# A change to a kernel

A Trainium2 kernel in Tile for eight cores. Each change is traced through the code before it is run; then its result is given, and at the end why.

## The inputs

From the reference program:

~~~python
kernel_name = 'mk_prb_d1_jaxref_r8_76b629'
~~~

The reference program's inputs, by name, type and shape, before any split over the cores:

~~~text
L0_attn_x: bfloat16 [16, 256, 128]
L0_attn_Wq: bfloat16 [128, 128]
L0_attn_bq: bfloat16 [128]
L0_attn_Wk: bfloat16 [128, 128]
L0_attn_bk: bfloat16 [128]
L0_attn_Wv: bfloat16 [128, 128]
L0_attn_bv: bfloat16 [128]
L0_attn_Wo: bfloat16 [128, 128]
L0_attn_bo: bfloat16 [128]
L0_attn_rel_emb: bfloat16 [32, 16]
L0_ffn_router_weight: bfloat16 [8, 128]
L0_ffn_router_bias: bfloat16 [8]
L0_ffn_gate_up_proj: bfloat16 [8, 512, 128]
L0_ffn_gate_up_proj_bias: bfloat16 [8, 512]
L0_ffn_down_proj: bfloat16 [8, 128, 256]
L0_ffn_down_proj_bias: bfloat16 [8, 128]
~~~

## The kernel

This version passes the check below.

~~~python
import math
from contextlib import ExitStack
import ml_dtypes
import numpy as np
import concourse.bass as bass
from concourse import mybir
from concourse.dve_ops import TENSOR_ADD_SAT
from concourse.libnrt import (
    TRN2_NUM_CORES_PER_NODE,
    PhysicalAddress,
    get_dma_mask_from_physical,
    logical_to_physical_core_id,
)
ACT = mybir.ActivationFunctionType
ALU = mybir.AluOpType
AX = mybir.AxisListType
F32 = mybir.dt.float32
BF = mybir.dt.bfloat16
H, HD, D, N, T = 16, 8, 128, 256, 512
E, I = 8, 256
SCALE = HD ** -0.5
ALPHA, LIMIT = 1.702, 7.0
SILU_CAP = ALPHA * LIMIT / (1.0 + math.exp(-ALPHA * LIMIT))
NEG = -1e30
EPS = 1e-5
LIFT = 75.0
SUM_MIN, SUM_MAX, BIAS_MAX = 1e-28, 1e36, 8.0
GOOD = 2 * (128 * 4 * H + 32 * H)
PLAIN = 8
ON_POOL = (7, 10, 13)
ONE_HEAD = {1: (0, 1), 3: (2, 3), 4: (4, 5), 6: (6,), 7: (7,)}
NCORES = 8
NODE = TRN2_NUM_CORES_PER_NODE
def input_shard_spec():
    return {"L0_attn_x": (("core_a", "core_b", "hbm"), None, None)}
def _one_hot():
    n = np.arange(N)
    large = 16 + (
        np.log(np.maximum(n, 1).astype(np.float32) / 16) / math.log(128 / 16) * 16
    ).astype(np.int32)
    bucket = np.where(n < 16, n, np.minimum(large, 31))
    table = np.zeros((32, 384), np.float32)
    table[bucket, 255 - n] = 1.0
    return table.astype(ml_dtypes.bfloat16)
def _constants():
    c = np.zeros((128, 780), np.float32)
    c[:, 0:128] = np.eye(128)
    c[:, 128:256] = np.eye(128)[:, ::-1]
    for r in range(128):
        h = r // 8
        c[r, 256 + 128 * (h // 8) + 64 + h % 8] = -1.0
    for r in range(64):
        c[r, 512 + r // 8] = 1.0
    for i in range(8):
        c[64 + i, 512 + i] = 1.0
        c[64 + i, 522:524] = 1.0
    for h in range(16):
        c[h, 524 + 128 * (h // 8) + 64 + h % 8] = 1.0
    return c.astype(ml_dtypes.bfloat16)
def _arms(arm):
    rank = arm.logical % NCORES
    base = arm.logical - rank
    phys = [
        logical_to_physical_core_id(base + r, arm.node_id_4, trn_type="TRN2")
        for r in range(NCORES)
    ]
    masks = [0] + [get_dma_mask_from_physical(phys[r], phys[0]) for r in range(1, NCORES)]
    return rank, phys, masks
def kernel(tc, ins, outs):
    nc = tc.nc
    pe, act, dve, pool = (
        mybir.EngineType.PE, mybir.EngineType.Activation, mybir.EngineType.DVE, mybir.EngineType.Pool,
    )
    x = ins["L0_attn_x"]
    xf = x[:, :, :].flatten_outer_dims()
    out = outs[0]
    gu = ins["L0_ffn_gate_up_proj"][:, :, :].flatten_outer_dims()
    dn = ins["L0_ffn_down_proj"][:, :, :].flatten_outer_dims()
    const_d = nc.inline_tensor(_constants(), name="constants")
    onehot_d = nc.inline_tensor(_one_hot(), name="rel_onehot")
    tz = nc.dram_tensor("rel_rows", [H, 384], BF)
    cd = nc.dram_tensor("combine_rows", [E, T], BF)
    def row(ap):
        return ap[:].rearrange("(o d) -> o d", o=1)
    with (
        tc.sbuf_pool(name="sb", bufs=1) as sb,
        tc.sbuf_pool(name="work", bufs=3) as wk,
        tc.psum_pool(name="psF", bufs=2) as psF,
        tc.psum_pool(name="psO", bufs=1) as psO,
        tc.psum_pool(name="psY", bufs=1) as psY,
        ExitStack() as late,
        tc.manual_schedule(engines={pe, act, dve, pool}),
    ):
        st = sb.tile([64, 128], BF, name="st")
        nc.vector.memset(st[:], 0.0)
        eps = sb.tile([128, 1], F32, name="eps")
        nc.vector.memset(eps[:], EPS)
        xt = sb.tile([128, 4, 128], BF, name="xt")
        nc.sync.dma_start(out=xt[:], in_=xf.rearrange("(p t) d -> p t d", t=4))
        rel = sb.tile([32, H], BF, name="rel")
        nc.gpsimd.dma_start(out=rel[:], in_=ins["L0_attn_rel_emb"][:, :])
        oneh = sb.tile([32, 384], BF, name="oneh")
        nc.scalar.dma_start(out=oneh[:], in_=onehot_d[:, :])
        con = sb.tile([128, 780], BF, name="con")
        nc.sync.dma_start(out=con[:], in_=const_d[:, :])
        wst = sb.tile([128, 4, 128], BF, name="wst")
        nc.sync.dma_start(out=wst[:, 0, :], in_=ins["L0_attn_Wq"][:, :])
        nc.sync.dma_start(out=wst[:, 1, :], in_=ins["L0_attn_Wk"][:, :])
        nc.sync.dma_start(out=st[41:42, :], in_=row(ins["L0_attn_bq"]))
        nc.sync.dma_start(out=st[42:43, :], in_=row(ins["L0_attn_bk"]))
        warm = sb.tile([128, 1], F32, name="warm")
        nc.scalar.activation(warm[:], eps[:], ACT.Sqrt)
        nc.gpsimd.dma_start(
            out=st[0:32, :],
            in_=ins["L0_ffn_gate_up_proj_bias"][:, :].rearrange("e (t p) -> (e t) p", p=128),
        )
        nc.gpsimd.dma_start(out=st[32:40, :], in_=ins["L0_ffn_router_weight"][:, :])
        nc.gpsimd.dma_start(out=st[40:41, :], in_=row(ins["L0_attn_bv"]))
        rb = sb.tile([128, E], BF, name="rb")
        nc.gpsimd.dma_start(out=rb[:], in_=row(ins["L0_ffn_router_bias"]).broadcast_to([128, E]))
        nc.gpsimd.dma_start(out=wst[:, 2, :], in_=ins["L0_attn_Wv"][:, :])
        nc.gpsimd.dma_start(out=wst[:, 3, :], in_=ins["L0_attn_Wo"][:, :])
        ident = con[:, 0:128]
        ones = sb.tile([1, 128], BF, name="ones")
        nc.vector.memset(ones[:], 1.0)
        zero = sb.tile([128, 1], BF, name="zero")
        nc.vector.memset(zero[:], 0.0)
        wp = sb.tile([128, 2, 2, 128], BF, name="wp")
        nc.vector.memset(wp[:], 0.0)
        va = sb.tile([128, 4, H, HD + 1], BF, name="va")
        nc.vector.memset(va[:, :, :, HD], 1.0)
        tsb = sb.tile([H, 384], BF, name="tsb")
        nc.vector.memset(tsb[:, 256:384], NEG)
        qT = sb.tile([128, 2, T], BF, name="qT")
        nc.vector.memset(qT[64:128], 0.0)
        pt = psF.tile([H, 384], F32, name="pt", tag="F")
        nc.tensor.matmul(pt[:], lhsT=rel[:], rhs=oneh[:], start=True, stop=True)
        nc.scalar.activation(tsb[:, 0:256], pt[:, 0:256], ACT.Copy, scale=SCALE)
        nc.sync.dma_start(out=tz[:, :], in_=tsb[:])
        guT = sb.tile([128, E * 2 * I], BF, name="guT")
        def load_gate_up(i):
            nc.sync.dma_start_transpose(
                out=guT[:, i * 1024:(i + 1) * 1024], in_=gu[i * 1024:(i + 1) * 1024, :]
            )
        load_gate_up(0)
        bt = sb.tile([128, H, 256], BF, name="bt")
        for h0, h1 in ((0, 2), (2, 8), (8, 16)):
            src = bass.AP(tensor=tz, offset=384 * h0, ap=[[1, 128], [384, h1 - h0], [1, 256]])
            nc.sync.dma_start(out=bt[:, h0:h1, :], in_=src)
        for i in range(1, 4):
            load_gate_up(i)
        db = sb.tile([E, 128], BF, name="db")
        nc.gpsimd.dma_start(out=db[:], in_=ins["L0_ffn_down_proj_bias"][:, :])
        bo = sb.tile([1, 128], BF, name="bo")
        nc.gpsimd.dma_start(out=bo[:], in_=row(ins["L0_attn_bo"]))
        every = sb.tile([128, NCORES, 4, 128], BF, name="every")
        nc.gpsimd.memset(every[:], 0.0)
        stats = sb.tile([128, 4, 6], F32, name="stats")
        mv = sb.tile([128, 4, 2], F32, name="mv")
        for t in range(4):
            nc.vector.bn_stats(stats[:, t, :], xt[:, t, :])
        for t in range(4):
            nc.vector.bn_aggr(mv[:, t, :], stats[:, t, :])
        rstd = sb.tile([128, 4], F32, name="rstd")
        nc.scalar.activation(rstd[:], mv[:, :, 1], ACT.Sqrt, bias=eps[:])
        nc.scalar.activation(warm[:], eps[:], ACT.Exp)
        nc.vector.reciprocal(rstd[:], rstd[:])
        xn = sb.tile([128, 4, 128], BF, name="xn")
        for t in range(4):
            nc.vector.tensor_scalar(
                xn[:, t, :], xt[:, t, :], mv[:, t, 0:1], rstd[:, t:t + 1], op0=ALU.subtract, op1=ALU.mult
            )
        wT = sb.tile([128, 4, 128], BF, name="wT")
        early = ExitStack()
        psP = early.enter_context(tc.psum_pool(name="psP", bufs=1))
        pw = psP.tile([128, 4, 128], BF, name="pw")
        pst = psO.tile([128, 2, 64], BF, name="pst", tag="O")
        for w in range(2):
            nc.tensor.transpose(pw[:, w, :], wst[:, w, :], ident)
        nc.vector.tensor_copy(wT[:, 0:2, :], pw[:, 0:2, :])
        nc.vector.tensor_copy(wp[:, :, :, 0:64], pw[:, 0:2, :].rearrange("p w (a c) -> p w a c", a=2))
        xnT = sb.tile([128, T], BF, name="xnT")
        px = psF.tile([128, T], BF, name="px", tag="F")
        for t in range(4):
            nc.tensor.transpose(px[:, t * 128:(t + 1) * 128], xn[:, t, :], ident)
        def tokens(b):
            nc.vector.tensor_copy(
                xnT[:, b * N:(b + 1) * N].rearrange("d (p t) -> d t p", t=4),
                px[:].rearrange("d (t p) -> d t p", t=4)[:, :, 64 * b:64 * b + 64],
            )
        tokens(0)
        nc.tensor.transpose(pst[:, 0, :], st[:], con[0:64, 0:64])
        nc.tensor.transpose(pst[0:64, 1, :], st[:, 64:128], con[0:64, 0:64])
        cols = sb.tile([128, 43], F32, name="cols")
        nc.vector.tensor_copy(cols[:], pst[:, 0, 0:43])
        mask = sb.tile([128, 12], F32, name="mask")
        nc.vector.tensor_copy(mask[:], con[:, 512:524])
        nc.vector.tensor_copy(mask[0:64, 8:12:2], pst[0:64, 0, 41:43])
        nc.vector.tensor_copy(mask[0:64, 9:12:2], pst[0:64, 1, 41:43])
        colb = sb.tile([128, 9], BF, name="colb")
        nc.vector.tensor_copy(colb[:], pst[:, 0, 32:41])
        tokens(1)
        tmx = sb.tile([H, 1], F32, name="tmx")
        nc.vector.tensor_reduce(tmx[:], tsb[:, 0:256], axis=AX.X, op=ALU.max)
        tmb = sb.tile([H, 1], BF, name="tmb")
        nc.vector.tensor_scalar(tmb[:], tmx[:], -1.0, None, op0=ALU.mult)
        qk = sb.tile([128, 2, T], BF, name="qk")
        kT = sb.tile([128, 2, T], BF, name="kT")
        km = sb.tile([128, 8, 2, T], BF, name="km")
        half = [slice(0, N), slice(N, T)]
        def packed(b):
            pqk = psF.tile([128, 2, N], F32, name="pqk", tag="F")
            for w in (1, 0):
                nc.tensor.matmul(pqk[:, w, :], lhsT=wT[:, w, :], rhs=xnT[:, half[b]], start=True, stop=True)
            for w in (1, 0):
                nc.scalar.activation(qk[:, w, half[b]], pqk[:, w, :], ACT.Identity, bias=cols[:, 41 + w:42 + w])
        def project(w, a, dst):
            nc.tensor.matmul(dst, lhsT=wp[:, w, a, :], rhs=xnT[:], start=True, stop=True)
        def project_out(w, a, src):
            r = 64 + 64 * w
            nc.scalar.activation(
                (qT, kT)[w][0:r, a, :], src[0:r], ACT.Identity, bias=mask[0:r, 8 + 2 * w + a:9 + 2 * w + a]
            )
        packed(0)
        pk0 = psP.tile([128, 512], F32, name="pk0")
        pq0 = psP.tile([128, 512], F32, name="pq0")
        project(1, 0, pk0[:])
        project(0, 0, pq0[:])
        project_out(1, 0, pk0[:])
        project_out(0, 0, pq0[:])
        for w in range(2, 4):
            nc.tensor.transpose(pw[:, w, :], wst[:, w, :], ident)
        pr = psF.tile([128, 5, E], F32, name="pr", tag="F")
        for a in range(2):
            nc.tensor.matmul(
                pr[:, 4, a:a + 1], lhsT=con[0:H, 524 + 128 * a:652 + 128 * a], rhs=tmb[:], start=True, stop=True
            )
        for t in range(4):
            nc.tensor.matmul(pr[:, t, :], lhsT=xnT[:, t * 128:(t + 1) * 128], rhs=colb[:, 0:8], start=True, stop=True)
        lg = sb.tile([128, 4, E], F32, name="lg")
        top = sb.tile([128, 4, 8], F32, name="top")
        sel = sb.tile([128, 4, E], F32, name="sel")
        le = sb.tile([128, 4, E], F32, name="le")
        ee = sb.tile([128, 4, E], F32, name="ee")
        es = sb.tile([128, 4], F32, name="es")
        cmb = sb.tile([128, 4, E], BF, name="cmb")
        kx = sb.tile([128, 2, T], BF, name="kx")
        pk = sb.tile([128, 2, T], BF, name="pk")
        top1 = sb.tile([128, T], BF, name="top1")
        def scan(j, b):
            op, init = ((ALU.max, NEG), (ALU.min, -NEG))[j]
            nc.vector.tensor_tensor_scan(
                kx[:, j, half[b]], zero[:].broadcast_to([128, N]), qk[:, 1, half[b]], init, op0=ALU.add, op1=op
            )
        def ends(b):
            c = half[b]
            nc.vector.tensor_tensor(pk[:, :, c], kx[:, :, c], qk[:, 0:1, c].broadcast_to([128, 2, N]), op=ALU.mult)
        def larger(b):
            c = half[b]
            nc.vector.tensor_tensor(top1[:, c], pk[:, 0, c], pk[:, 1, c], op=ALU.max)
        shifts = {}
        def shift_in(b, tiles):
            psh = psF.tile([128, 2, N], F32, name="psh", tag="F")
            for a in tiles:
                nc.tensor.matmul(
                    psh[:, a, :], lhsT=con[:, 256 + 128 * a:384 + 128 * a], rhs=top1[:, half[b]], start=True, stop=True
                )
            shifts[b] = psh
        def shift_out(b, tiles):
            psh = shifts[b]
            for a in tiles:
                nc.scalar.activation(
                    qT[64:72, a, half[b]], psh[64:72, a], ACT.Identity, bias=lb[64:72, a:a + 1]
                )
        def one_head(eng, i, a, b):
            c = half[b]
            if eng is nc.scalar:
                eng.activation(km[:, i, a, c], kT[:, a, c], ACT.Copy, scale=mask[:, i:i + 1])
            elif eng is nc.vector:
                eng.tensor_scalar(km[:, i, a, c], kT[:, a, c], mask[:, i:i + 1], None, op0=ALU.mult)
            else:
                eng.tensor_tensor(km[:, i, a, c], kT[:, a, c], mask[:, i:i + 1].broadcast_to([128, N]), op=ALU.mult)
        scan(0, 0)
        scan(1, 0)
        nc.vector.tensor_copy(wT[:, 2:4, :], pw[:, 2:4, :])
        pk1 = psP.tile([128, 512], F32, name="pk1")
        pq1 = psY.tile([128, 512], F32, name="pq1", tag="Y")
        project(1, 1, pk1[:])
        project(0, 1, pq1[:])
        project_out(1, 1, pk1[:])
        early.close()
        psS = late.enter_context(tc.psum_pool(name="psS", bufs=2, reuse_waits="tile"))
        ss = []
        for i in range(8):
            one_head(nc.gpsimd, i, 1, 0)
        good = sb.tile([128, 160], BF, name="good")
        nc.gpsimd.memset(good[:], 0.0)
        nc.gpsimd.tensor_scalar(good[0:32, 128:144], rel[:], -BIAS_MAX / SCALE, None, op0=ALU.is_ge)
        nc.gpsimd.tensor_scalar(good[0:32, 144:160], rel[:], BIAS_MAX / SCALE, None, op0=ALU.is_le)
        ends(0)
        lb = sb.tile([128, 2], F32, name="lb")
        nc.vector.tensor_scalar(lb[:], pr[:, 4, 0:2], LIFT, None, op0=ALU.add)
        one_head(nc.vector, 0, 0, 0)
        one_head(nc.vector, 1, 0, 0)
        larger(0)
        nc.vector.tensor_tensor(lg[:], pr[:, 0:4, :], rb[:].unsqueeze(1).broadcast_to([128, 4, E]), op=ALU.add)
        one_head(nc.vector, 2, 0, 0)
        for t in range(4):
            nc.vector.max(top[:, t, :], lg[:, t, :])
        eb = sb.tile([128, H, 128], BF, name="eb")
        def bias_factors(step):
            nc.scalar.activation(eb[:, 2 * step:2 * step + 2, :], bt[:, 2 * step:2 * step + 2, 127::-1], ACT.Exp)
        def biases(step, s, plain):
            for j in range(2):
                h = 2 * (step % 8) + j
                diag = bt[:, h:h + 1, 255:127:-1].broadcast_to([128, 2, 128])
                nc.tensor.matmul(
                    s[:, j, 0:256].rearrange("p (c q) -> p c q", c=2), lhsT=ident, rhs=diag,
                    start=plain, stop=not plain,
                )
                if plain:
                    nc.tensor.matmul(s[:, j, 256:384], lhsT=ident, rhs=bt[:, h, 127::-1], start=False, stop=False)
        def products(step, s, plain):
            q0 = step // 8 * N
            for j in range(2):
                h = 2 * (step % 8) + j
                a, i = h // 8, h % 8
                qv = qT[:, a, q0:q0 + N]
                for c in range(2):
                    dst = s[:, j, 0:128] if c == 0 else s[:, j, 256:384]
                    if plain:
                        nc.tensor.matmul(
                            dst, lhsT=km[:, i, a, q0:q0 + 128], rhs=qv[:, c * 128:c * 128 + 128], start=False, stop=False
                        )
                if not plain:
                    nc.tensor.matmul(
                        s[:, j, :].rearrange("p (c q) -> p c q", c=2)[:, :, 0:128], lhsT=km[:, i, a, q0:q0 + 128],
                        rhs=qv.rearrange("p (c q) -> p c q", c=2), start=True, stop=False,
                    )
                nc.tensor.matmul(
                    s[:, j, 128:256], lhsT=km[:, i, a, q0 + 128:q0 + N], rhs=qT[:, a, q0 + 128:q0 + N],
                    start=False, stop=plain,
                )
        def scores(step):
            ss.append(psS.tile([128, 2, 512], F32, name="s", tag="S"))
            for part in (biases, products) if step < PLAIN else (products, biases):
                part(step, ss[step], step < PLAIN)
        ss.append(psS.tile([128, 2, 512], F32, name="s", tag="S"))
        biases(0, ss[0], True)
        shift_in(0, (0,))
        shift_out(0, (0,))
        project_out(0, 1, pq1[:])
        nc.vector.tensor_tensor(le[:], lg[:], top[:, :, 0:1].broadcast_to([128, 4, E]), op=ALU.subtract)
        nc.vector.tensor_tensor(sel[:], lg[:], top[:, :, 3:4].broadcast_to([128, 4, E]), op=ALU.is_ge)
        products(0, ss[0], True)
        shift_in(0, (1,))
        pv = psO.tile([128, 4, 128], F32, name="pv", tag="O")
        for t in range(4):
            nc.tensor.matmul(pv[:, t, :], lhsT=xnT[:, t * 128:(t + 1) * 128], rhs=wT[:, 2, :], start=True, stop=True)
        nc.scalar.activation(ee[:], le[:], ACT.Exp)
        one_head(nc.vector, 3, 0, 0)
        nc.vector.tensor_copy(va[:, :, :, 0:HD], pv[:].rearrange("p t (h e) -> p t h e", h=H))
        nc.vector.tensor_tensor(ee[:], ee[:], sel[:], op=ALU.mult)
        one_head(nc.vector, 4, 0, 0)
        nc.vector.reduce_sum(es[:], ee[:], axis=AX.X)
        one_head(nc.vector, 5, 0, 0)
        nc.vector.reciprocal(es[:], es[:])
        one_head(nc.vector, 6, 0, 0)
        nc.vector.tensor_tensor(cmb[:], ee[:], es[:].unsqueeze(2).broadcast_to([128, 4, E]), op=ALU.mult)
        one_head(nc.vector, 7, 0, 0)
        scores(1)
        for i in range(8):
            one_head(nc.gpsimd, i, 1, 1)
        u1 = sb.tile([128, 16, T], BF, name="u1")
        sg = sb.tile([128, 16, T], BF, name="sg")
        gb = sb.tile([128, 32], F32, name="gb")
        ub = sb.tile([128, 32], F32, name="ub")
        nc.vector.tensor_scalar(ub[:], cols[:, 0:32], 1.0, None, op0=ALU.add)
        nc.vector.tensor_scalar(gb[:], cols[:, 0:32], ALPHA, None, op0=ALU.mult)
        ups = [(e, i) for e in range(E) for i in range(2)]
        def up(step):
            e, i = ups[step]
            pu = psF.tile([128, T], F32, name="pu", tag="F")
            col = e * 2 * I + I + i * 128
            nc.tensor.matmul(pu[:], lhsT=guT[:, col:col + 128], rhs=xnT[:], start=True, stop=True)
            jc = e * 4 + 2 + i
            nc.vector.custom_op(
                TENSOR_ADD_SAT, out=u1[:, step, :], in0=pu[:],
                in1=ub[:, jc:jc + 1].broadcast_to([128, T]), s0=LIMIT + 1.0, s1=1.0 - LIMIT,
            )
            nc.gpsimd.tensor_tensor(u1[:, step, :], u1[:, step, :], cb[:, ups[step][0], :], op=ALU.mult)
        pgs = {}
        def gate_products(pair):
            pg = psS.tile([128, 2, 512], F32, name="pg", tag="S")
            for k in range(2):
                e, i = ups[2 * pair + k]
                col = e * 2 * I + i * 128
                nc.tensor.matmul(pg[:, k, :], lhsT=guT[:, col:col + 128], rhs=xnT[:], start=True, stop=True)
            pgs[pair] = pg
        def gates(pair):
            pg = pgs[pair]
            for k in range(2):
                e, i = ups[2 * pair + k]
                jc = e * 4 + i
                nc.scalar.activation(
                    sg[:, 2 * pair + k, :], pg[:, k, :], ACT.Silu, bias=gb[:, jc:jc + 1], scale=ALPHA
                )
        cS = sb.tile([E, T], BF, name="cS")
        cT = sb.tile([E, T], BF, name="cT")
        cb = sb.tile([128, E, T], BF, name="cb")
        dnT = sb.tile([128, 2, E * 128], BF, name="dnT")
        def transposed(b, on):
            po = psF.tile([128, N], BF, name="po", tag="F")
            for t in range(2):
                nc.tensor.transpose(po[:, t * 128:(t + 1) * 128], on[:, t, :, :].rearrange("p h e -> p (h e)"), ident)
            nc.vector.tensor_copy(oT[:, half[b]], po[:])
        def rows(y):
            nc.tensor.matmul(
                y[:].rearrange("p t d -> p (t d)"), lhsT=ident, rhs=xt[:].rearrange("p t d -> p (t d)"),
                start=True, stop=False,
            )
            for t in range(4):
                nc.tensor.matmul(y[:, t, :], lhsT=cT[:, t:T:4], rhs=db[:], start=False, stop=False)
            for t in range(4):
                nc.tensor.matmul(y[:, t, :], lhsT=ones[:], rhs=brow[:], start=False, stop=False)
        def attended(y):
            for t in range(4):
                nc.tensor.matmul(y[:, t, :], lhsT=oT[:, t:T:4], rhs=wT[:, 3, :], start=False, stop=False)
        def normalised(b, o):
            nc.vector.tensor_scalar(ll[:, b], o[:, :, :, HD], 1e-30, None, op0=ALU.max)
            rl = wk.tile([128, 2, H], F32, name="rl", tag="rl")
            nc.vector.reciprocal(rl[:], ll[:, b])
            on = wk.tile([128, 2, H, HD], BF, name="on", tag="on")
            nc.vector.tensor_tensor(
                on[:], o[:, :, :, 0:HD], rl[:].unsqueeze(3).broadcast_to([128, 2, H, HD]), op=ALU.mult
            )
            return on
        def values(step, p, o):
            b = step // 8
            for j in range(2):
                h = 2 * (step % 8) + j
                v0, v1 = va[:, 2 * b, h, :], va[:, 2 * b + 1, h, :]
                nc.tensor.matmul(o[:, 0, h, :], lhsT=p[:, j, 0:128], rhs=v0, start=True, stop=True)
                nc.tensor.matmul(o[:, 1, h, :], lhsT=p[:, j, 256:384], rhs=v0, start=True, stop=False)
                nc.tensor.matmul(o[:, 1, h, :], lhsT=p[:, j, 128:256], rhs=v1, start=False, stop=True)
        oT = sb.tile([128, T], BF, name="oT")
        ll = sb.tile([128, 2, 2, H], F32, name="ll")
        y = None
        for step in range(16):
            b, hp = step // 8, step % 8
            p = wk.tile([128, 2, 384], BF, name="p", tag="P")
            nc.scalar.activation(p[:], ss[step][:, :, 0:384], ACT.Exp)
            if 6 <= step < 14:
                bias_factors(step - 6)
            if step >= PLAIN:
                nc.vector.tensor_tensor(
                    p[:, :, 256:384], p[:, :, 256:384], eb[:, 2 * hp:2 * hp + 2, :], op=ALU.mult
                )
            if step == 0:
                shift_out(0, (1,))
            if step == 2:
                packed(1)
            if step == 5:
                shift_out(1, (0, 1))
            for i in ONE_HEAD.get(step, ()):
                one_head(nc.scalar, i, 0, 1)
            if hp == 0:
                o = psO.tile([128, 2, H, HD + 1], F32, name="o", tag="O")
            if step == 4:
                shift_in(1, (0, 1))
            if step == 9:
                transposed(0, on)
            if step >= 2:
                up(step - 2)
            if step + 2 < 16:
                scores(step + 2)
            else:
                gate_products(step - 14)
            if step == 15:
                gates(0)
                gates(1)
            values(step, p, o)
            if step == 0:
                pc = psF.tile([E, T], BF, name="pc", tag="F")
                for t in range(4):
                    nc.tensor.transpose(pc[:, t * 128:(t + 1) * 128], cmb[:, t, :], ident)
                nc.vector.tensor_scalar(cS[:], pc[:], 1.0 / ALPHA, None, op0=ALU.mult)
                nc.sync.dma_start(out=cd[:, :], in_=cS[:])
                for j in range(2):
                    nc.sync.dma_start(
                        out=cb[:, 4 * j:4 * j + 4, :],
                        in_=bass.AP(tensor=cd, offset=4 * j * T, ap=[[0, 128], [T, 4], [1, T]]),
                    )
                nc.sync.dma_start_transpose(out=dnT[:], in_=dn)
                nc.vector.tensor_copy(cT[:], pc[:])
            if step == 2:
                scan(0, 1)
                scan(1, 1)
                ends(1)
                larger(1)
            if step == 1:
                pb = psF.tile([1, 128], F32, name="pb", tag="F")
                nc.tensor.matmul(pb[:], lhsT=colb[:, 8:9], rhs=wT[:, 3, :], start=True, stop=True)
                brow = sb.tile([1, 128], BF, name="brow")
                nc.vector.tensor_tensor(brow[:], pb[:], bo[:], op=ALU.add)
            if step == 2:
                y = psY.tile([128, 4, 128], F32, name="y", tag="Y")
                rows(y)
            if hp == 7:
                on = normalised(b, o)
                if b == 1:
                    up(14)
                    up(15)
                    transposed(1, on)
        def cap(step):
            nc.vector.tensor_scalar(sg[:, step, :], sg[:, step, :], SILU_CAP, None, op0=ALU.min)
        def down(step, y, pooled=()):
            e, i = ups[step]
            ac = wk.tile([128, T], BF, name="ac", tag="ac")
            eng = nc.gpsimd if step in pooled else nc.vector
            eng.tensor_tensor(ac[:], sg[:, step, :], u1[:, step, :], op=ALU.mult)
            for t in range(4):
                nc.tensor.matmul(
                    y[:, t, :], lhsT=ac[:, t:T:4], rhs=dnT[:, i, e * 128:(e + 1) * 128],
                    start=False, stop=(step == 15 and t == 3),
                )
        ls = ll[:].rearrange("p b t h -> p (b t h)")
        nc.gpsimd.tensor_scalar(good[:, 0:64], ls, SUM_MIN, None, op0=ALU.is_ge)
        nc.gpsimd.tensor_scalar(good[:, 64:128], ls, SUM_MAX, None, op0=ALU.is_le)
        total = sb.tile([1, 1], F32, name="total")
        bad = sb.tile([1, 1], mybir.dt.int32, name="bad")
        def counted():
            pn = psF.tile([1, 160], F32, name="pn", tag="F")
            nc.tensor.matmul(pn[:], lhsT=va[:, 0, 0, HD:HD + 1], rhs=good[:], start=True, stop=True)
            return pn
        def decided(pn):
            nc.vector.reduce_sum(total[:], pn[:], axis=AX.X)
            nc.vector.tensor_scalar(bad[:], total[:], GOOD - 0.5, None, op0=ALU.is_lt)
        def exact():
            nc.vector.memset(qT[64:72], 0.0)
            top2 = sb.tile([128, 2, 2, 2, 128], BF, name="top2")
            nc.vector.memset(top2[:], 0.0)
            for step in range(16):
                b, h0 = step // 8, 2 * (step % 8)
                a, q0 = h0 // 8, b * N
                s = psS.tile([128, 2, 512], F32, name="s", tag="S")
                for j in range(2):
                    h = h0 + j
                    for c in range(2):
                        nc.tensor.matmul(
                            s[:, j, c * 128:128 + 256 * c], lhsT=con[:, 128:256], rhs=bt[:, h, 128 - 128 * c:256],
                            start=True, stop=False,
                        )
                        nc.tensor.matmul(
                            s[:, j, c * 128:128 + 256 * c], lhsT=qT[:, a, q0 + c * 128:q0 + (c + 1) * 128],
                            rhs=km[:, h % 8, a, q0:q0 + (c + 1) * 128], start=False, stop=True,
                        )
                for c in range(2):
                    nc.vector.tensor_reduce(
                        top2[:, b, a, c, 64 + h0 % 8:66 + h0 % 8], s[:, :, c * 128:128 + 256 * c], axis=AX.X, op=ALU.max
                    )
            for b in range(2):
                for a in range(2):
                    pm = psF.tile([128, N], BF, name="pm", tag="F")
                    for c in range(2):
                        nc.tensor.transpose(pm[:, c * 128:(c + 1) * 128], top2[:, b, a, c, :], ident)
                    nc.scalar.activation(qT[64:72, a, half[b]], pm[64:72], ACT.Copy, scale=-1.0)
            for b in range(2):
                o = psO.tile([128, 2, H, HD + 1], F32, name="o", tag="O")
                for step in range(8 * b, 8 * b + 8):
                    s = psS.tile([128, 2, 512], F32, name="s", tag="S")
                    biases(step, s, True)
                    products(step, s, True)
                    p = wk.tile([128, 2, 384], BF, name="p", tag="P")
                    nc.scalar.activation(p[:], s[:, :, 0:384], ACT.Exp)
                    values(step, p, o)
                on = normalised(b, o)
                po = psF.tile([128, N], BF, name="po", tag="F")
                for t in range(2):
                    nc.tensor.transpose(po[:, t * 128:(t + 1) * 128], on[:, t, :, :].rearrange("p h e -> p (h e)"), ident)
                nc.scalar.copy(oT[:, half[b]], po[:])
            again = psO.tile([128, 4, 128], F32, name="again", tag="O")
            rows(again)
            attended(again)
            for step in range(16):
                down(step, again)
            result(again)
        cap(0)
        attended(y)
        for step in range(16):
            if step % 2 == 0 and step // 2 + 2 < 8:
                gate_products(step // 2 + 2)
                gates(step // 2 + 2)
            if step < 15:
                cap(step + 1)
            down(step, y, ON_POOL)
            if step == 10:
                pn = counted()
            if step == 12:
                decided(pn)
        mine = [sb.tile([128, 2, 128], BF, name=f"mine{k}") for k in range(2)]
        def result(y):
            nc.vector.tensor_copy(mine[0][:], y[:, 0:2])
            nc.scalar.copy(mine[1][:], y[:, 2:4])
        verdict = nc.values_load(bad[0:1, 0:1], engines=[pe, act, dve], min_val=0, max_val=1)
        result(y)
        with tc.If(verdict == 1):
            exact()
        with tc.collective(replica_groups=[list(range(NCORES))], shared_outs=[every[:]], sems=1) as cc:
            (recv,) = cc.sems
            for arm in tc.SwitchCoreId([mybir.EngineType.Pool], n=4 * NODE):
                rank, phys, masks = _arms(arm)
                if rank:
                    to = PhysicalAddress.from_phys(phys[0])
                    for k in range(2):
                        cc.remote_dma(
                            every[:, rank, 2 * k:2 * k + 2], mine[k][:], remote_sem=recv, pid=to.pnc,
                            routing_id=to.rid, dma_engine_mask=masks[rank],
                        )
                else:
                    cc.wait_entry_barrier(synchronizes=[every[:]])
                    cc.wait_inc(recv, 2 * sum(bin(k).count("1") for k in masks), acquire=[every[:]])
        of = out[:, :, :].flatten_outer_dims().rearrange("(r p t) d -> p r t d", p=128, t=4)
        for k in range(2):
            nc.scalar.dma_start(out=of[:, 0, 2 * k:2 * k + 2], in_=mine[k][:])
        nc.sync.dma_start(out=of[:, 1:NCORES], in_=every[:, 1:NCORES])
~~~

## The check

Each version is built for the chip and then run in the instruction-level simulator with its race detector on. The run must end, and the outputs must be finite and agree with the reference within bounds. A version can fail by a data race, a semaphore race, a deadlock, NaN or inf, wrong values, a read of memory that it has not written, or a refusal by the build. The simulator fills memory that was never written with NaN and refuses most reads of bytes that still belong to an earlier tile. Tile gives a tile its slot at its first write; tiles of one tag take their slots in the order in which the code first writes them, while other ready work may be reordered; a deadlock over slots is found when the kernel is built. The race detector takes semaphore waits and drains, with what follows from them, as order. Queue order serves between TensorE's matmuls and transposes, except in the row-tile case below; on another engine it does not order a compute instruction's write after an earlier compute instruction's read, whatever the distance. It also counts as data races, when nothing orders them, two engines on one PSUM bank and 32-partition quadrant, reads included; two matmuls from different row tiles of one tiling mode into one bank and quadrant; and two Pool instructions in which different Q7 cores both read or both write the same 16 partitions, the cores being counted from each operand's start partition. A wait on an engine's compute instruction covers its earlier compute instructions. Most reads of SBUF or PSUM bytes last written under another tensor's name are refused, padding included.

## Change 1, to the kernel above

~~~diff
--- before.py
+++ after.py
@@ -28,7 +28,7 @@
 GOOD = 2 * (128 * 4 * H + 32 * H)
 PLAIN = 8
 ON_POOL = (7, 10, 13)
-ONE_HEAD = {1: (0, 1), 3: (2, 3), 4: (4, 5), 6: (6,), 7: (7,)}
+ONE_HEAD = {1: (0, 1, 2, 3), 5: (4, 5), 6: (6, 7)}
 NCORES = 8
 NODE = TRN2_NUM_CORES_PER_NODE
 def input_shard_spec():
@@ -208,10 +208,14 @@
         kT = sb.tile([128, 2, T], BF, name="kT")
         km = sb.tile([128, 8, 2, T], BF, name="km")
         half = [slice(0, N), slice(N, T)]
-        def packed(b):
+        pqks = {}
+        def packed_products(b):
             pqk = psF.tile([128, 2, N], F32, name="pqk", tag="F")
             for w in (1, 0):
                 nc.tensor.matmul(pqk[:, w, :], lhsT=wT[:, w, :], rhs=xnT[:, half[b]], start=True, stop=True)
+            pqks[b] = pqk
+        def packed_out(b):
+            pqk = pqks[b]
             for w in (1, 0):
                 nc.scalar.activation(qk[:, w, half[b]], pqk[:, w, :], ACT.Identity, bias=cols[:, 41 + w:42 + w])
         def project(w, a, dst):
@@ -221,7 +225,8 @@
             nc.scalar.activation(
                 (qT, kT)[w][0:r, a, :], src[0:r], ACT.Identity, bias=mask[0:r, 8 + 2 * w + a:9 + 2 * w + a]
             )
-        packed(0)
+        packed_products(0)
+        packed_out(0)
         pk0 = psP.tile([128, 512], F32, name="pk0")
         pq0 = psP.tile([128, 512], F32, name="pq0")
         project(1, 0, pk0[:])
@@ -274,9 +279,7 @@
                 )
         def one_head(eng, i, a, b):
             c = half[b]
-            if eng is nc.scalar:
-                eng.activation(km[:, i, a, c], kT[:, a, c], ACT.Copy, scale=mask[:, i:i + 1])
-            elif eng is nc.vector:
+            if eng is nc.vector:
                 eng.tensor_scalar(km[:, i, a, c], kT[:, a, c], mask[:, i:i + 1], None, op0=ALU.mult)
             else:
                 eng.tensor_tensor(km[:, i, a, c], kT[:, a, c], mask[:, i:i + 1].broadcast_to([128, N]), op=ALU.mult)
@@ -354,11 +357,12 @@
         nc.vector.tensor_tensor(sel[:], lg[:], top[:, :, 3:4].broadcast_to([128, 4, E]), op=ALU.is_ge)
         products(0, ss[0], True)
         shift_in(0, (1,))
+        nc.scalar.activation(ee[:], le[:], ACT.Exp)
+        one_head(nc.vector, 3, 0, 0)
+        scores(1)
         pv = psO.tile([128, 4, 128], F32, name="pv", tag="O")
         for t in range(4):
             nc.tensor.matmul(pv[:, t, :], lhsT=xnT[:, t * 128:(t + 1) * 128], rhs=wT[:, 2, :], start=True, stop=True)
-        nc.scalar.activation(ee[:], le[:], ACT.Exp)
-        one_head(nc.vector, 3, 0, 0)
         nc.vector.tensor_copy(va[:, :, :, 0:HD], pv[:].rearrange("p t (h e) -> p t h e", h=H))
         nc.vector.tensor_tensor(ee[:], ee[:], sel[:], op=ALU.mult)
         one_head(nc.vector, 4, 0, 0)
@@ -368,7 +372,6 @@
         one_head(nc.vector, 6, 0, 0)
         nc.vector.tensor_tensor(cmb[:], ee[:], es[:].unsqueeze(2).broadcast_to([128, 4, E]), op=ALU.mult)
         one_head(nc.vector, 7, 0, 0)
-        scores(1)
         for i in range(8):
             one_head(nc.gpsimd, i, 1, 1)
         u1 = sb.tile([128, 16, T], BF, name="u1")
@@ -409,8 +412,7 @@
         cT = sb.tile([E, T], BF, name="cT")
         cb = sb.tile([128, E, T], BF, name="cb")
         dnT = sb.tile([128, 2, E * 128], BF, name="dnT")
-        def transposed(b, on):
-            po = psF.tile([128, N], BF, name="po", tag="F")
+        def transposed(b, on, po):
             for t in range(2):
                 nc.tensor.transpose(po[:, t * 128:(t + 1) * 128], on[:, t, :, :].rearrange("p h e -> p (h e)"), ident)
             nc.vector.tensor_copy(oT[:, half[b]], po[:])
@@ -458,18 +460,16 @@
                 )
             if step == 0:
                 shift_out(0, (1,))
-            if step == 2:
-                packed(1)
-            if step == 5:
+            if step == 1:
+                packed_out(1)
+            if step == 4:
                 shift_out(1, (0, 1))
-            for i in ONE_HEAD.get(step, ()):
-                one_head(nc.scalar, i, 0, 1)
             if hp == 0:
                 o = psO.tile([128, 2, H, HD + 1], F32, name="o", tag="O")
-            if step == 4:
+            if step == 3:
                 shift_in(1, (0, 1))
             if step == 9:
-                transposed(0, on)
+                transposed(0, on, psF.tile([128, N], BF, name="po", tag="F"))
             if step >= 2:
                 up(step - 2)
             if step + 2 < 16:
@@ -479,6 +479,8 @@
             if step == 15:
                 gates(0)
                 gates(1)
+            if step == 0:
+                packed_products(1)
             values(step, p, o)
             if step == 0:
                 pc = psF.tile([E, T], BF, name="pc", tag="F")
@@ -493,35 +495,40 @@
                     )
                 nc.sync.dma_start_transpose(out=dnT[:], in_=dn)
                 nc.vector.tensor_copy(cT[:], pc[:])
-            if step == 2:
+            if step == 1:
                 scan(0, 1)
                 scan(1, 1)
                 ends(1)
                 larger(1)
-            if step == 1:
                 pb = psF.tile([1, 128], F32, name="pb", tag="F")
                 nc.tensor.matmul(pb[:], lhsT=colb[:, 8:9], rhs=wT[:, 3, :], start=True, stop=True)
                 brow = sb.tile([1, 128], BF, name="brow")
                 nc.vector.tensor_tensor(brow[:], pb[:], bo[:], op=ALU.add)
-            if step == 2:
-                y = psY.tile([128, 4, 128], F32, name="y", tag="Y")
-                rows(y)
+            for i in ONE_HEAD.get(step, ()):
+                one_head(nc.vector, i, 0, 1)
             if hp == 7:
                 on = normalised(b, o)
                 if b == 1:
+                    po = psO.tile([128, N], BF, name="po", tag="O")
                     up(14)
                     up(15)
-                    transposed(1, on)
+                    y = psY.tile([128, 4, 128], F32, name="y", tag="Y")
+                    rows(y)
+                    gate_products(2)
+                    transposed(1, on, po)
+                    gate_products(3)
         def cap(step):
             nc.vector.tensor_scalar(sg[:, step, :], sg[:, step, :], SILU_CAP, None, op0=ALU.min)
-        def down(step, y, pooled=()):
+        acs = {}
+        def weighted(step, eng):
+            ac = wk.tile([128, T], BF, name="ac", tag="ac", bufs=6)
+            eng.tensor_tensor(ac[:], sg[:, step, :], u1[:, step, :], op=ALU.mult)
+            acs[step] = ac
+        def down(step, y):
             e, i = ups[step]
-            ac = wk.tile([128, T], BF, name="ac", tag="ac")
-            eng = nc.gpsimd if step in pooled else nc.vector
-            eng.tensor_tensor(ac[:], sg[:, step, :], u1[:, step, :], op=ALU.mult)
             for t in range(4):
                 nc.tensor.matmul(
-                    y[:, t, :], lhsT=ac[:, t:T:4], rhs=dnT[:, i, e * 128:(e + 1) * 128],
+                    y[:, t, :], lhsT=acs[step][:, t:T:4], rhs=dnT[:, i, e * 128:(e + 1) * 128],
                     start=False, stop=(step == 15 and t == 3),
                 )
         ls = ll[:].rearrange("p b t h -> p (b t h)")
@@ -583,21 +590,28 @@
             rows(again)
             attended(again)
             for step in range(16):
+                weighted(step, nc.vector)
                 down(step, again)
             result(again)
         cap(0)
-        attended(y)
         for step in range(16):
             if step % 2 == 0 and step // 2 + 2 < 8:
-                gate_products(step // 2 + 2)
+                if step >= 4:
+                    gate_products(step // 2 + 2)
                 gates(step // 2 + 2)
             if step < 15:
                 cap(step + 1)
-            down(step, y, ON_POOL)
+            weighted(step, nc.gpsimd if step in ON_POOL else nc.vector)
+            if step == 1:
+                attended(y)
             if step == 10:
                 pn = counted()
             if step == 12:
                 decided(pn)
+            if step >= 2:
+                down(step - 2, y)
+        down(14, y)
+        down(15, y)
         mine = [sb.tile([128, 2, 128], BF, name=f"mine{k}") for k in range(2)]
         def result(y):
             nc.vector.tensor_copy(mine[0][:], y[:, 0:2])
~~~

### Trace

1. Hunks, in order.
- ONE_HEAD: half-1 head masking regrouped to loop steps 1, 5 and 6.
- `packed` splits into `packed_products` (tag F tile, kept in `pqks`) and `packed_out` (ACT, writes qk).
- `one_head` loses its ACT arm.
- `scores(1)` and the `ee` Exp move ahead of `pv` (tags S and O).
- `transposed` takes its PSUM tile from the caller.
- Loop: packed_products(1) to step 0, packed_out(1) and the scans to step 1, shift_in(1) to 3, shift_out(1) to 4, one_head to DVE.
- End of step 15: `po` moves to tag O for b=1; `y` and `rows(y)` move here from step 2; gate_products(2) and (3) come early.
- `down` splits into `weighted` (tag ac, bufs=6) and matmuls, which trail by two steps; `attended(y)` goes to step 1 of the last loop.

2. New names. `packed(0)` and `packed(1)` are both replaced, and `pqks[b] = pqk` precedes each `packed_out`. Both calls of `transposed` carry three arguments. No `one_head(nc.scalar, ...)` remains. `acs[step]` is set by `weighted` before `down` in the last loop (write at step s, read at s+2; 14 and 15 after it) and in `exact()`. `y` is None until step 15, and its first user is `rows(y)` on the next line. Names close.

3. scores(1), early: does it read unwritten km? Step 1 uses h=2,3, a=0, q0=0, so km[:,2,0] and km[:,3,0], half 0. Head 2 is masked after `lg`; `one_head(nc.vector, 3, 0, 0)` now stands directly before `scores(1)`. qT rows 64:72 for a=0 come from `shift_out(0, (0,))`, earlier. `ss` has length 1, so the append gives ss[1], and its slot is the second S slot. No read is early.

4. Tag F, two slots, in first-write order: pt, px, pqk(0), pr, psh, psh, pqk(1), pc, pb, pu0, psh, pu1, pu2 and on. Can a slot wait close a cycle?
- pqk(1) (PE, step 0, after scores(2)) needs the first psh, freed by `shift_out(0, (0,))` before the loop.
- pc needs the second psh, freed by `shift_out(0, (1,))`, ACT step 0 after Exp(0). Exp(0) needs only products(0).
- pb (PE step 1) needs pqk(1), freed by packed_out(1) on ACT step 1, behind Exp(1). Exp(1) needs scores(1), issued long before.
- pu0 needs pc, read by the cS and cT copies on DVE step 0.
- psh of step 3 needs pb, read by `brow` on DVE step 1; pu1 needs pu0, read by DVE step 2.
- pu2 (PE step 4) needs psh, freed by shift_out(1) on ACT step 4, behind Exp(4). Exp(4) needs scores(4), issued by PE at step 2.
Every releaser stands on an engine whose earlier work does not need the waiter. No cycle.

5. DVE at step 1: scan(0,1) waits for packed_out(1), ACT step 1. `brow` waits for pb, which PE issues after scores(3) and values(1). scores(3) needs Exp(1) and km heads 6 and 7, masked before the loop. values(1) needs p(1). None waits for the step 1 scans. This holds without a loop of waits.

6. Half-1 operands. scores(8) is issued at step 6. It reads heads 0,1 (masked at step 1) and qT rows 64:72, half 1, written by shift_out(1) at step 4 from shift_in(1) at step 3, whose top1 half comes from larger(1) at step 1. scores(9), step 7, reads heads 2,3 from step 1. scores(10), step 8, reads 4,5 from step 5. scores(11), step 9, reads 6,7 from step 6. The a=1 heads remain on Pool before the loop. All eight a=0 heads are covered once. The DVE operation is the same multiplication by mask as the removed ACT scale, on SBUF operands starting at partition 0.

7. PSUM groups. packed_products writes 2×256 fp32, exactly one bank; each matmul is complete in itself, so the second first_mm only clears bits. In y, the first matmul of `rows` has start=True over all 128 partitions and 512 columns; attended and down then use start=False. The last loop issues attended(y) at step 1, down(0) at step 2, and down(15) last with stop. The Trainium skill's PSUM page states that a matmul without first_mm adds where the bit is set, so no partial sum is lost. gate_products between them write other banks.

8. Tag O: pst, pv, o(0), o(8), po. Could `po` overwrite o(8) too soon, or deadlock? Its tile() precedes up(14), but its slot is taken at the first transpose. o(8)'s last reader is the multiply in `normalised(1)`, DVE, before up(14). PE runs up(14), up(15), rows, gate_products(2), then the transposes; DVE runs normalised, the two custom ops, then the oT copy. up(14) needs pu12 read (step 14), up(15) needs pu13 read (step 15). No back wait. po is 512 B in a bank-sized slot. The exact path's o comes after the oT copy. Tag Y: pq1's reader `project_out(0, 1, pq1[:])` precedes the loop, so y gets its slot freely.

9. Tag S: ss[14], ss[15], pg0 (step 14, after Exp(14)), pg1 (step 15, after Exp(15)), pg2, pg3. pg2 needs gates(0), pg3 gates(1); both are issued on ACT at step 15 before `values`. Last loop: step 0 gives gates(2), step 2 gates(3), steps 4, 6, 8, 10 give products and gates of pairs 4 to 7. pg4 waits for gates(2) only. Each pair occurs once, none is read before it is written. cap(4) at step 3 follows gates(2) at step 0; cap(8) at step 7 follows gates(4) at step 4; cap(15) at step 14 follows gates(7).

10. Tag ac, six slots: weighted(6) needs down(0), which PE issues at step 2; weighted(13) on Pool needs down(7), issued at step 9; weighted(15) needs down(9), issued at step 11. At most three are live, so no slot deadlock. PE's gate_products(4) stands before down(2) and needs only ACT. Pool's weighted ops follow the two `good` comparisons and read u1 on the same partitions that the same cores wrote. Pool touches SBUF only. In `exact()`, weighted and down alternate on DVE and PE.

11. Space: three more 1024-byte slots against large slack. Whether `tile()` takes `bufs=6` beside the pool's 3 is not visible in the printed lines; nothing printed refuses it.

12. `pn` at step 10 needs an F slot: pu14 and pu15 are read on DVE before the last loop. `decided` at step 12 follows. The verdict load comes after, unchanged.

13. Weighing: no fault was found. The riskiest new access is `po` on tag O at the end of step 15, closed by `on = normalised(b, o)` standing before it on DVE; next is scores(1) before pv, closed by `one_head(nc.vector, 3, 0, 0)` moved above it. What remains is the per-tag `bufs` argument. The forecast is a pass.

Verdict before the run: it passes the check (chance of passing: 86 in 100).

### Result

The version passed the check.

## Why change 1 passed

A near version read memory that it had not written, or went out of bounds:

~~~text
concourse.bass_interp.WorkerFailure: Worker process crashed during simulation: 1 (exit code 1), 2 (exit code 1), 3 (exit code 1), 4 (exit code 1), 5 (exit code 1), 6 (exit code 1), 7 (exit code 1), 8 (exit code 1)
Worker 1 raised RuntimeError: Attempt to read data for sbuf tensor km_221 (id: 39) accessed memory that's uninitialized
(The other workers' errors are in this exception's `raised`, and on stderr.)
~~~

From that version to this one:

~~~diff
--- before.py
+++ after.py
@@ -359,9 +359,9 @@
         shift_in(0, (1,))
         nc.scalar.activation(ee[:], le[:], ACT.Exp)
+        one_head(nc.vector, 3, 0, 0)
         scores(1)
         pv = psO.tile([128, 4, 128], F32, name="pv", tag="O")
         for t in range(4):
             nc.tensor.matmul(pv[:, t, :], lhsT=xnT[:, t * 128:(t + 1) * 128], rhs=wT[:, 2, :], start=True, stop=True)
-        one_head(nc.vector, 3, 0, 0)
         nc.vector.tensor_copy(va[:, :, :, 0:HD], pv[:].rearrange("p t (h e) -> p t h e", h=H))
         nc.vector.tensor_tensor(ee[:], ee[:], sel[:], op=ALU.mult)
~~~

The easiest place to break was the early `scores(1)`. Step 1 is plain, so `products` gives h = 2 and 3. For j = 1 it reads `km[:, i, a, q0:q0 + 128]` and then `km[:, i, a, q0 + 128:q0 + N]` with i = 3, a = 0, q0 = 0.

The only writer of those bytes is `one_head(nc.vector, 3, 0, 0)`. In this version it stands directly above `scores(1)`, so the matmul comes after the write in the code and Tile makes it wait. Head 2 was masked earlier, after `lg`.

The near version differs only there: its `one_head(nc.vector, 3, 0, 0)` follows the `pv` matmuls. The read then precedes the write in the code, and Tile has no earlier write to order it after. The simulator reported `sbuf tensor km_221` as uninitialized; the message names the tensor only, but the place of head 3's mask is the whole difference between the two versions and moving it up ends the failure, so head 3 is the slice meant. The kernel before the change had `scores(1)` below head 7's mask, which covered it.

The deciding rule comes from the check's statement and the message: a matmul's read of memory never written is refused. That the tracking follows code order comes from Tile's handling of access history.

On a chip. No chip run of this version is shown, and a pass in the simulator leaves that open.

The trace in hindsight. The forecast was right. Step 3 decided it: it found that `scores(1)` reads heads 2 and 3 of half 0 and named the line that writes head 3 first, the very line whose position the near version differs in. Recounted were the tag F chain, the half-1 heads against steps 6 to 9, the gate pairs, the cap order, and the six `ac` slots with weighted(15) needing down(9) at step 11. Step 11 left open whether `tile()` takes `bufs=6`, which the printed lines do not show; the pass settles it, and also the slot orders of tags F, O, S and ac at build time.

To carry over. When a matmul block is moved ahead of other work, list each slice it reads for its own step's heads and find the line above its new place that writes that slice; a slice's only writer left below gives a read of unwritten memory.
